# A change to a kernel

A Trainium2 kernel in Tile for eight cores. Each change is traced through the code before it is run; then its result is given, and at the end why.

## The inputs

From the reference program:

~~~python
kernel_name = 'mk_decoder_postln_d1_seqx_r8_ddc8bf'
~~~

The reference program's inputs, by name, type and shape, before any split over the cores:

~~~text
x: bfloat16 [4, 512, 128]
ctx_1024: bfloat16 [4, 77, 128]
L0_attn_W_qkv: bfloat16 [384, 128]
L0_attn_W_o: bfloat16 [128, 128]
L0_xattn_Wq: bfloat16 [128, 128]
L0_xattn_bq: bfloat16 [128]
L0_xattn_Wk: bfloat16 [128, 128]
L0_xattn_bk: bfloat16 [128]
L0_xattn_Wv: bfloat16 [128, 128]
L0_xattn_bv: bfloat16 [128]
L0_xattn_Wo: bfloat16 [128, 128]
L0_xattn_bo: bfloat16 [128]
L0_ffn_Wg: bfloat16 [128, 8]
L0_ffn_W1: bfloat16 [8, 128, 512]
L0_ffn_b1: bfloat16 [8, 512]
L0_ffn_W2: bfloat16 [8, 512, 128]
L0_ffn_b2: bfloat16 [8, 128]
~~~

## The kernel

This version passes the check below. Lines that stand in the diff are not repeated here, as marked.

~~~python
import contextlib
import numpy as np
import concourse.bass as bass
from concourse import mybir
BF = mybir.dt.bfloat16
F32 = mybir.dt.float32
I32 = mybir.dt.int32
ACTF = mybir.ActivationFunctionType
ALU = mybir.AluOpType
AX = mybir.AxisListType
PSUM = bass.MemoryType.PSUM
ET = mybir.EngineType
H, HD, D, E, HID = 16, 8, 128, 8, 512
SK = 77
# ... lines 15 to 20 stand in the diff
        "x": (("core_a", "core_b"), None, None),
        "ctx_1024": (("core_a", "core_b"), None, None),
    }
def _tables():
# ... lines 25 to 38 stand in the diff
        tabf[:, 128 + j] = ((pos % 32) // 8 == j) * HD ** -0.5
    for row in range(16):
        r, j = row // 2, row % 2
        tabf[row, 132] = 4 * (r // 2) + BLKS[r % 2][j]
    return np.ascontiguousarray(tab).astype(ml_dtypes.bfloat16), tabf.astype(np.float32)
def kernel(tc, ins, outs):
    nc = tc.nc
    out = outs[0]
    tab_np, tabf_np = _tables()
    tab_d = nc.inline_tensor(tab_np, name="tab")
    tabf_d = nc.inline_tensor(tabf_np, name="tabf")
# ... lines 50 to 56 stand in the diff
        def fbank(tag, shape, dt=F32, name="f"):
            return ps_f.tile(shape, dt, name=name, tag=tag)
# ... lines 59 to 158 stand in the diff
        nc.gpsimd.tensor_copy(out=pidf[:], in_=pid_i[0:16, :])
        pre = cst.tile([16, 2, 128], BF, name="pre")
        for i, (ct_, add) in enumerate(((-1.0, 0.0), (-3.0, 3.0))):
            a = cst.tile([16, 1], F32, name=f"ordA{i}")
            nc.gpsimd.tensor_scalar(out=a[:], in0=tc_[0:16, :], scalar1=ct_, scalar2=add, op0=ALU.mult, op1=ALU.add)
            b = cst.tile([16, 1], F32, name=f"ordB{i}")
            nc.gpsimd.tensor_scalar(out=b[:], in0=pidf[:], scalar1=2.0, scalar2=a[:], op0=ALU.mult, op1=ALU.add)
            m1 = cst.tile([16, 1], F32, name=f"ordM{i}")
            nc.gpsimd.tensor_scalar(out=m1[:], in0=tabf[0:16, 132:133], scalar1=b[:], scalar2=None, op0=ALU.is_lt)
            pmul(pre[:, i, :], ones[0:16, :], m1[:])
        wgf = cst.tile([128, E], F32, name="wgf")
        nc.gpsimd.tensor_copy(out=wgf[:], in_=wg[:])
        sel = cst.tile([128, 2, 2], BF, name="sel")
# ... lines 172 to 245 stand in the diff
        def heads_out(i):
            pvt, ca, cb, _ = banks[i]
            rl = wk.tile([128, H, 1], F32, name="rl")
            nc.vector.reciprocal(out=rl[:], in_=pvt[:, :, HD:HD + 1])
            at = wk.tile([128, H, HD], BF, name="at")
            nc.vector.tensor_tensor(
                out=at[:], in0=pvt[:, :, 0:HD], in1=rl[:].to_broadcast([128, H, HD]), op=ALU.mult
            )
            mm(cb, at[:].rearrange("p h d -> p (h d)"), ident)
        def guard(pvt, lo, hi, i, n):
            sl = pvt[:, :, lo:hi]
            junk = wk.tile([128, H, hi - lo], BF, name="junk")
            nc.vector.tensor_scalar(
                out=junk[:], in0=sl, scalar1=1e-13, scalar2=0.0, op0=ALU.is_ge, op1=ALU.add, accum_out=good[:, i, n:n + 1]
            )
            nc.vector.tensor_scalar(
                out=junk[:], in0=sl, scalar1=1e13, scalar2=0.0, op0=ALU.is_le, op1=ALU.add,
                accum_out=good[:, i, n + 1:n + 2],
            )
# ... lines 265 to 271 stand in the diff
            mm(ca, woT, aT[:], start=False)
            yield
            sq = wk.tile([128, 128], BF, name="sq")
            nc.scalar.activation(out=sq[:], in_=ca, func=ACTF.Square)
            mm(cb, onesd[:], sq[:])
            caf = wk.tile([128, 128], BF, name="caf")
            nc.vector.tensor_copy(out=caf[:], in_=ca)
            yield
            r = wk.tile([128, 128], F32, name="r")
            nc.scalar.activation(out=r[:], in_=cb, func=ACTF.Ln, bias=epsc[:])
            mm(cb, wqxT, caf[:])
            nc.scalar.activation(out=r[:], in_=r[:], func=ACTF.Exp, scale=-0.5)
            yield
            q = wk.tile([128, 128], F32, name="q")
            nc.vector.tensor_tensor(out=q[:], in0=cb, in1=r[:], op=ALU.mult)
            nc.vector.tensor_scalar(out=qx[i][:], in0=q[:], scalar1=bcf[:, 0:1], scalar2=None, op0=ALU.add)
            yield
            nc.vector.tensor_tensor(out=x1r[i][:], in0=ca, in1=r[:], op=ALU.mult)
            nc.gpsimd.tensor_scalar(
                out=x1r[i][:], in0=x1r[i][:], scalar1=1.0, scalar2=bcf[:, 2:3], op0=ALU.mult, op1=ALU.add
            )
            guard(pvt, HD, HD + 2, i, 0)
        def chain2(i):
            pvt, ca, cb, lgp = banks[i]
            heads_out(i)
            mm(ca, x1r[i][:], identf, stop=False)
            yield
            aT = wk.tile([128, 128], BF, name="aT")
            nc.vector.tensor_copy(out=aT[:], in_=cb)
            mm(ca, aT[:], woxT, start=False)
            yield
            st = wk.tile([128, 6], F32, name="st2")
            nc.vector.bn_stats(out=st[:], in_=ca)
            mv = wk.tile([128, 2], F32, name="mv2")
            nc.vector.bn_aggr(out=mv[:], in_=st[:])
# ... lines 307 to 329 stand in the diff
            s, gp = key
            sc = ps_sc.tile([128, 2, 512], F32, name="sc", tag="sc")
            sc_t[key] = sc
            for gi in range(2):
                g = gp * 2 + gi
                r = slice(32 * g, 32 * g + 32)
                if s in SLOT:
                    ks, qs, _, _ = SLOT[s]
                    mm(sc[:, gi, :], kT[r, ks, :], qbd[r, qs, :, :].rearrange("p j q -> p (j q)"))
                else:
                    for j in range(4):
                        mm(sc[0:SK, gi, j * 128:(j + 1) * 128], kbd[r, j, :], qx[s][r, :], start=(j == 0))
        def X(key):
            s, gp = key
            pr = pp.tile([128, 2, 4, 128], BF, name="pr", tag="pr")
            pr_t[key] = pr
            n = 128 if s in SLOT else SK
            nc.scalar.activation(
# ... lines 348 to 358 stand in the diff
            pr = pr_t.pop(key)
            for gi in range(2):
                for j in range(4):
                    h = (gp * 2 + gi) * 4 + j
                    if s in SLOT:
                        for vslot, blk in SLOT[s][3]:
# ... lines 365 to 379 stand in the diff
        kx0 = cst.tile([128, SK], BF, name="kx0")
        kbd = cst.tile([128, 4, SK], BF, name="kbd")
# ... lines 382 to 401 stand in the diff
                for j in range(4):
                    pmul(kbd[:, j, :], kx0[:], hmask[j])
                nc.vector.tensor_tensor(
# ... lines 405 to 519 stand in the diff
        for i in range(2):
            nc.vector.max(out=mx[:, i, :], in_=lg[:, i, :])
        oh = cst.tile([128, 2, 17], BF, name="oh")
        nc.vector.tensor_tensor(
            out=oh[:, :, 0:16].rearrange("p i (k e) -> p i k e", k=2),
            in0=lg[:].unsqueeze(2).to_broadcast([128, 2, 2, 8]),
            in1=mx[:, :, 0:2].unsqueeze(3).to_broadcast([128, 2, 2, 8]), op=ALU.is_equal,
        )
        gs = cst.tile([128, 2, 2], F32, name="gs")
        nc.vector.tensor_tensor(out=gs[:], in0=good[:, :, 0:2], in1=good[:, :, 2:4], op=ALU.add)
# ... lines 530 to 537 stand in the diff
        nc.vector.tensor_copy(out=ct[:], in_=ct_p)
        call = cst.tile([16, 17], BF, name="call")
        with tc.collective(replica_groups=GROUP, shared_outs=[call[:]], sems=1) as cc:
            (recv,) = cc.sems
            inc = cc.remote_dma_broadcast_einops(call[:], ct[:], remote_sem=recv, repeat="R p f -> S (R p) f")
            cc.wait_inc(recv, inc, acquire=[call[:]])
        dm = cst.tile([128, 2, 8], F32, name="dm")
        nc.vector.tensor_tensor(out=dm[:], in0=mx[:], in1=mx[:, :, 0:1].to_broadcast([128, 2, 8]), op=ALU.subtract)
# ... lines 546 to 553 stand in the diff
        nc.vector.reciprocal(out=thn[:], in_=thn[:])
        ez = cst.tile([128, 2, 8], F32, name="ez")
        nc.vector.scalar_tensor_tensor(out=ez[:], in0=th[:], scalar=1.0, in1=thn[:], op0=ALU.add, op1=ALU.mult)
        z = cst.tile([128, 2, 1], F32, name="z")
        nc.vector.reduce_sum(out=z[:], in_=ez[:], axis=AX.X)
        s2 = cst.tile([128, 2, 1], F32, name="s2")
        nc.vector.tensor_tensor(out=s2[:], in0=ez[:, :, 0:1], in1=ez[:, :, 1:2], op=ALU.add)
        den = cst.tile([128, 2, 1], F32, name="den")
        nc.vector.scalar_tensor_tensor(out=den[:], in0=z[:], scalar=1e-9, in1=s2[:], op0=ALU.mult, op1=ALU.add)
        nc.vector.reciprocal(out=den[:], in_=den[:])
        wts = cst.tile([128, 2, 2], F32, name="wts")
        nc.vector.tensor_tensor(out=wts[:], in0=ez[:, :, 0:2], in1=den[:].to_broadcast([128, 2, 2]), op=ALU.mult)
        wo = cst.tile([128, 2, 2, 8], F32, name="wo")
        nc.vector.tensor_tensor(
            out=wo[:], in0=oh[:, :, 0:16].rearrange("p i (k e) -> p i k e", k=2),
# ... lines 569 to 580 stand in the diff
        tot1 = cst.tile([128, 1, E], F32, name="tot1")
        nc.vector.tensor_scalar(out=tot1[:], in0=cp[:, 2:3, 0:8], scalar1=CAP, scalar2=None, op0=ALU.min)
        p2 = cst.tile([128, 2, 2, 8], F32, name="p2")
        nc.vector.tensor_copy(out=p2[:, :, 0, :], in_=cp[:, 0:2, 0:8])
        nc.vector.tensor_tensor(
            out=p2[:, :, 1, :], in0=cp[:, 0:2, 8:16], in1=tot1[:].to_broadcast([128, 2, 8]), op=ALU.add
        )
        kw = cst.tile([128, 2, 2, 8], F32, name="kw")
# ... lines 589 to 624 stand in the diff
            with tc.collective(replica_groups=GROUP, shared_outs=[dst], sems=1) as cc:
                inc = cc.remote_dma_broadcast_einops(
                    dst, mine[:, i, :], remote_sem=cc.sems[0], repeat="R (t w) d -> S t R (w d)", sizes={"w": 2}
                )
                cc.wait_inc(cc.sems[0], inc, acquire=[dst])
            ev = dst.rearrange("t (b u) f -> t b u f", u=2)
# ... lines 631 to 641 stand in the diff
~~~

## The check

Each version is built for the chip and then run in the instruction-level simulator with its race detector on. The run must end, and the outputs must be finite and agree with the reference within bounds. A version can fail by a data race, a semaphore race, a deadlock, NaN or inf, wrong values, a read of memory that it has not written, or a refusal by the build. The simulator fills memory that was never written with NaN and refuses most reads of bytes that still belong to an earlier tile. Tile gives a tile its slot at its first write; tiles of one tag take their slots in the order in which the code first writes them, while other ready work may be reordered; a deadlock over slots is found when the kernel is built.

## Change 1, to the kernel above

~~~diff
--- before.py
+++ after.py
@@ -15,6 +15,7 @@
 CAP = 256.0
 EPS = 1e-5
 BLKS = ((0, 3), (1, 2))
+XBLK = ((0, 2, 3, 1, 3), (1, 0, 1, 0, 2))
 GROUP = [list(range(8))]
 def input_shard_spec():
     return {
@@ -25,14 +26,14 @@
     import ml_dtypes
     slopes = np.array([(2.0 ** -0.5) ** (i + 1) for i in range(H)])
     pos = np.arange(128)
-    tab = np.zeros((128, 3 * 128 + 4 * 32))
-    tab[:, 0:128] = np.eye(128)
-    tab[:, 128:256] = np.eye(128) - 1.0 / 128
-    tab[:, 256:384] = pos[:, None] <= pos[None, :]
-    for kb in range(4):
+    def weights(kb):
         blk = np.ones((128, H, 2))
         blk[:, :, 0] = np.exp(-slopes[None, :] * (kb * 128 + pos)[:, None])
-        tab[:, 384 + kb * 32:416 + kb * 32] = blk.reshape(128, 32)
+        return blk.reshape(128, 32)
+    none = np.zeros((128, 32))
+    wa = [weights(0), none, weights(1), weights(3), weights(2)]
+    wb = [weights(1), weights(0), weights(0), weights(2), none]
+    tab = np.concatenate([np.eye(128) - 1.0 / 128, *wa, *wb], axis=1)
     tabf = np.zeros((128, 128 + 8))
     tabf[:, 0:128] = np.eye(128)
     for j in range(4):
@@ -50,7 +51,8 @@
     with contextlib.ExitStack() as es:
         cst = es.enter_context(tc.tile_pool(name="cst", bufs=1))
         wk = es.enter_context(tc.tile_pool(name="wk", bufs=2))
-        pp = es.enter_context(tc.tile_pool(name="pp", bufs=4))
+        pp = es.enter_context(tc.tile_pool(name="pp", bufs=6))
+        dram = es.enter_context(tc.tile_pool(name="dram", bufs=1, space=bass.MemoryType.DRAM))
         ps_sc = es.enter_context(tc.tile_pool(name="ps_sc", bufs=2, space=PSUM))
         ps_b = es.enter_context(tc.tile_pool(name="ps_b", bufs=1, space=PSUM))
         ps_f = es.enter_context(tc.tile_pool(name="ps_f", bufs=1, space=PSUM))
@@ -59,100 +61,130 @@
         def mm(o, lhsT, rhs, start=True, stop=True):
             nc.tensor.matmul(o, lhsT=lhsT, rhs=rhs, start=start, stop=stop, skip_group_check=True)
         es.enter_context(tc.manual_schedule(engines={ET.PE, ET.Activation, ET.DVE, ET.SP}))
-        nc.scalar.preload_act_table_set("natural_log_exp_and_others")
-        ident_t = cst.tile([128, 128], BF, name="ident")
-        ident = ident_t[:]
-        nc.gpsimd.memset(ident, 1.0)
-        nc.gpsimd.affine_select(
-            out=ident, in_=ident, pattern=[[1, 128]], compare_op=ALU.is_equal, fill=0.0, base=0, channel_multiplier=-1
-        )
+        xs = cst.tile([128, 4, D], BF, name="xs")
+        nc.sync.dma_start(out=xs[:], in_=ins["x"][:, :, :].rearrange("b (p s) d -> p (b s) d", s=4))
         pid_i = cst.tile([128, 1], I32, name="pid_i")
-        nc.sync.dma_start(out=pid_i[:], in_=nc.partition_id_tensor[:, :].bitcast(I32).to_broadcast([128, 1]))
-        xs = cst.tile([128, 4, D], BF, name="xs")
-        nc.sync.dma_start(out=xs[:], in_=ins["x"][:, :, :].rearrange("b (s p) d -> p (b s) d", p=128))
+        nc.scalar.dma_start(out=pid_i[:], in_=nc.partition_id_tensor[:, :].bitcast(I32).to_broadcast([128, 1]))
         wqkv = cst.tile([128, 3, D], BF, name="wqkv")
         nc.scalar.dma_start(out=wqkv[:], in_=ins["L0_attn_W_qkv"][:, :].rearrange("(p s) d -> p s d", s=3))
+        nc.scalar.preload_act_table_set("natural_log_exp_and_others")
         tabf = cst.tile([128, 136], F32, name="tabf")
-        nc.scalar.dma_start(out=tabf[:], in_=tabf_d[:, :])
-        tab = cst.tile([128, 512], BF, name="tab")
+        nc.sync.dma_start(out=tabf[:], in_=tabf_d[:, :])
+        tab = cst.tile([128, 448], BF, name="tab")
         nc.sync.dma_start(out=tab[:], in_=tab_d[:, :])
-        wx = cst.tile([128, 5, D], BF, name="wx")
-        for i, n in enumerate(("L0_attn_W_o", "L0_xattn_Wo", "L0_xattn_Wk", "L0_xattn_Wv", "L0_xattn_Wq")):
-            nc.gpsimd.dma_start(out=wx[:, i, :], in_=ins[n][:, :])
         cx = cst.tile([SK, D], BF, name="cx")
         nc.sync.dma_start(out=cx[:], in_=ins["ctx_1024"][:, :, :].rearrange("b s d -> (b s) d"))
+        wx = cst.tile([128, 5, D], BF, name="wx")
+        w1 = cst.tile([128, E, HID], BF, name="w1")
+        w2 = cst.tile([128, E, 4, D], BF, name="w2")
+        for q in range(2):
+            nc.sync.dma_start(
+                out=w1[:, 4 * q:4 * q + 4, :], in_=ins["L0_ffn_W1"][4 * q:4 * q + 4, :, :].rearrange("e d h -> d e h")
+            )
         bcol = cst.tile([128, 3], BF, name="bcol")
         for i, n in enumerate(("L0_xattn_bq", "L0_xattn_bk", "L0_xattn_bo")):
             nc.sync.dma_start(out=bcol[:, i:i + 1], in_=ins[n][:].unsqueeze(1))
         bvb = cst.tile([SK, D], BF, name="bvb")
         nc.sync.dma_start(out=bvb[:], in_=ins["L0_xattn_bv"][:].unsqueeze(0).to_broadcast([SK, D]))
-        b1t = cst.tile([128, HID], BF, name="b1t")
-        nc.gpsimd.memset(b1t[:], 0.0)
-        nc.sync.dma_start(out=b1t[0:E, :], in_=ins["L0_ffn_b1"][:, :])
-        w1 = cst.tile([128, E, HID], BF, name="w1")
-        w2 = cst.tile([128, E, 4, D], BF, name="w2")
-        for q in range(2):
-            nc.sync.dma_start(
-                out=w1[:, 4 * q:4 * q + 4, :], in_=ins["L0_ffn_W1"][4 * q:4 * q + 4, :, :].rearrange("e d h -> d e h")
-            )
-        b2t = cst.tile([E, D], BF, name="b2t")
-        nc.sync.dma_start(out=b2t[:], in_=ins["L0_ffn_b2"][:, :])
+        b1t = cst.tile([E, HID], BF, name="b1t")
+        nc.sync.dma_start(out=b1t[:], in_=ins["L0_ffn_b1"][:, :])
         wg = cst.tile([128, E], BF, name="wg")
         nc.sync.dma_start(out=wg[:], in_=ins["L0_ffn_Wg"][:, :])
+        zeros = cst.tile([128, 512], BF, name="zeros")
+        nc.vector.memset(zeros[:], 0.0)
+        ident_t = cst.tile([128, 128], BF, name="ident")
+        ident = ident_t[:]
+        ones = cst.tile([128, 128], BF, name="ones")
+        b2f = cst.tile([128, E, D], BF, name="b2f")
+        row0 = cst.tile([128, 128], BF, name="row0")
+        with tc.manual_schedule(engines={ET.Pool}):
+            nc.gpsimd.memset(ident, 1.0)
+            nc.gpsimd.affine_select(
+                out=ident, in_=ident, pattern=[[1, 128]], compare_op=ALU.is_equal, fill=0.0, base=0,
+                channel_multiplier=-1,
+            )
+            for i, n in enumerate(("L0_attn_W_o", "L0_xattn_Wo", "L0_xattn_Wk", "L0_xattn_Wv", "L0_xattn_Wq")):
+                nc.gpsimd.dma_start(out=wx[:, i, :], in_=ins[n][:, :])
+            nc.gpsimd.memset(ones[:], 1.0)
+            nc.gpsimd.memset(b2f[:], 0.0)
+            nc.gpsimd.memset(row0[:], 0.0)
+            nc.gpsimd.memset(row0[0:1, :], 1.0)
+        nc.sync.dma_start(out=b2f[0:1, :, :], in_=ins["L0_ffn_b2"][:, :].unsqueeze(0))
         for q in range(2):
             nc.sync.dma_start(
                 out=w2[:, 4 * q:4 * q + 4, :, :],
                 in_=ins["L0_ffn_W2"][4 * q:4 * q + 4, :, :].rearrange("e (p c) d -> p e c d", p=128),
             )
-        cmat, tri = tab[:, 128:256], tab[:, 256:384]
-        walibi = tab[:, 384:512].rearrange("p (k h c) -> p k h c", k=4, c=2)
+        cmat = tab[:, 0:128]
         identf = tabf[:, 0:128]
         hmask = [tabf[:, 128 + j:129 + j] for j in range(4)]
+        onesd = cst.tile([128, 128], BF, name="onesd")
+        nc.vector.memset(onesd[:], 1.0 / 128)
+        mhalf = cst.tile([128, 2], F32, name="mhalf")
+        nc.vector.memset(mhalf[:], -0.5)
+        epsc = cst.tile([128, 1], F32, name="epsc")
+        nc.vector.memset(epsc[:], EPS)
+        selA = cst.tile([128, 5, 32], BF, name="selA")
+        selD = cst.tile([128, 5, 32], BF, name="selD")
+        for n in range(5):
+            a, b = (ident[:, 32 * XBLK[t][n]:32 * XBLK[t][n] + 32] for t in range(2))
+            nc.vector.tensor_copy(out=selA[:, n, :], in_=a)
+            nc.vector.tensor_tensor(out=selD[:, n, :], in0=b, in1=a, op=ALU.subtract)
         t_i = cst.tile([128, 1], I32, name="t_i")
         nc.vector.tensor_scalar(out=t_i[:], in0=pid_i[:], scalar1=1, scalar2=None, op0=ALU.bitwise_and)
         tc_ = cst.tile([128, 1], F32, name="tcol")
         nc.vector.tensor_copy(out=tc_[:], in_=t_i[:])
         ncol = cst.tile([128, 1], F32, name="ncol")
         nc.vector.tensor_scalar(out=ncol[:], in0=t_i[:], scalar1=-1.0, scalar2=1.0, op0=ALU.mult, op1=ALU.add)
-        idN = cst.tile([128, 128], BF, name="idN")
-        nc.vector.tensor_scalar(out=idN[:], in0=ident, scalar1=ncol[:], scalar2=None, op0=ALU.mult)
-        idT = cst.tile([128, 128], BF, name="idT")
-        nc.vector.tensor_scalar(out=idT[:], in0=ident, scalar1=tc_[:], scalar2=None, op0=ALU.mult)
-        zeros = cst.tile([128, 128], BF, name="zeros")
-        nc.gpsimd.memset(zeros[:], 0.0)
-        ones = cst.tile([128, 128], BF, name="ones")
-        nc.gpsimd.memset(ones[:], 1.0)
-        onesd = cst.tile([128, 128], BF, name="onesd")
-        nc.gpsimd.memset(onesd[:], 1.0 / 128)
-        nonesd = cst.tile([128, 128], BF, name="nonesd")
-        nc.gpsimd.memset(nonesd[:], -1.0 / 128)
-        mhalf = cst.tile([128, 2], F32, name="mhalf")
-        nc.gpsimd.memset(mhalf[:], -0.5)
-        epsc = cst.tile([128, 1], F32, name="epsc")
-        nc.gpsimd.memset(epsc[:], EPS)
+        sx = cst.tile([128, 5, 32], BF, name="sx")
+        nc.vector.scalar_tensor_tensor(
+            out=sx[:], in0=selD[:], scalar=tc_[:], in1=selA[:], op0=ALU.mult, op1=ALU.add
+        )
+        warm = ps_sc.tile([128, 2, 512], F32, name="warm", tag="sc")
+        for n in range(9):
+            mm(warm[:, n % 2, :], zeros[:, 0:128], zeros[:])
+        xT = cst.tile([128, 5, 128], BF, name="xT")
+        wT = cst.tile([128, 3, 128], BF, name="wT")
+        xa = ps_sc.tile([128, 2, 512], F32, name="xa", tag="sc")
+        xav = xa[:, 0, 0:384].rearrange("d (n j s) -> d n j s", n=3, s=4)
+        for s in range(4):
+            mm(xav[:, :, :, s], xs[:, s, :], sx[:, 0:3, :], start=(s == 0))
+        xb = ps_b.tile([128, 512], F32, name="xb", tag="bk0")
+        xbv = xb[:, 0:256].rearrange("d (n j s) -> d n j s", n=2, s=4)
+        for s in range(4):
+            mm(xbv[:, :, :, s], xs[:, s, :], sx[:, 3:5, :], start=(s == 0))
+        nc.vector.tensor_copy(out=xT[:, 0, :], in_=xa[:, 0, 0:128])
+        nc.scalar.copy(out=xT[:, 1:3, :].rearrange("p s q -> p (s q)"), in_=xa[:, 0, 128:384])
+        tpw = fbank("fA", [128, 3, 128], name="tpw")
+        tpv = tpw[:].rearrange("d s q -> d (s q)").rearrange("d (p s) -> d s p", s=3)
+        for i in range(3):
+            mm(tpv[:, i, :], wqkv[:, i, :], ident, start=(i == 0))
+        nc.vector.tensor_copy(out=wT[:, 0:2, :], in_=tpw[:, 0:2, :])
+        nc.scalar.copy(out=xT[:, 3:5, :].rearrange("p s q -> p (s q)"), in_=xb[:, 0:256])
+        qbd = cst.tile([128, 3, 4, 128], BF, name="qbd")
+        kT = cst.tile([128, 4, 128], BF, name="kT")
+        qb = ps_b.tile([128, 512], F32, name="qb", tag="bk1")
+        qc = fbank("fB", [128, 512], name="qc")
+        mm(qb[:, 0:128], wT[:, 0, :], xT[:, 0, :])
+        mm(qc[:, 0:128], wT[:, 1, :], xT[:, 0, :])
+        mm(qc[:, 128:256], wT[:, 0, :], xT[:, 0, :], start=False)
+        def qmask(slot, src, js):
+            n = js[1] - js[0]
+            nc.vector.tensor_tensor(
+                out=qbd[:, slot, js[0]:js[1], :], in0=src.unsqueeze(1).to_broadcast([128, n, 128]),
+                in1=tabf[:, 128 + js[0]:128 + js[1]].unsqueeze(2).to_broadcast([128, n, 128]), op=ALU.mult,
+            )
+        qmask(0, qb[:, 0:128], (0, 3))
+        nc.scalar.copy(out=kT[:, 0, :], in_=qc[:, 0:128])
+        nc.scalar.activation(out=qbd[:, 0, 3, :], in_=qc[:, 128:256], func=ACTF.Copy, scale=hmask[3])
         def pmul(o, src, col):
             nc.gpsimd.tensor_scalar(out=o, in0=src, scalar1=col, scalar2=0.0, op0=ALU.mult, op1=ALU.add)
-        masks = cst.tile([128, 2, 128], BF, name="masks")
-        antit = cst.tile([128, 128], BF, name="antit")
-        nc.gpsimd.tensor_scalar(out=antit[:], in0=tri, scalar1=-1.0, scalar2=1.0, op0=ALU.mult, op1=ALU.add)
-        pmul(masks[:, 0, :], antit[:], tc_[:])
-        nc.gpsimd.tensor_tensor(out=masks[:, 0, :], in0=masks[:, 0, :], in1=tri, op=ALU.add)
         wt = cst.tile([128, 5, H, 2], BF, name="wt")
-        nc.gpsimd.tensor_copy(out=wt[:, 0:2], in_=walibi[:, 0:2])
+        wtv = wt[:].rearrange("p s h c -> p (s h c)")
+        wtb = cst.tile([128, 160], BF, name="wtb")
+        pmul(wtb[:], tab[:, 288:448], tc_[:])
         va = cst.tile([128, 5, H, HD + 2], BF, name="va")
-        nc.gpsimd.tensor_copy(out=va[:, 0, :, HD:HD + 2], in_=wt[:, 0])
-        pmul(wt[:, 2], walibi[:, 1], tc_[:])
-        pmul(wt[:, 3], walibi[:, 2], ncol[:])
-        pmul(masks[:, 1, :], antit[:], ncol[:])
-        nc.gpsimd.tensor_tensor(out=masks[:, 1, :], in0=masks[:, 1, :], in1=tri, op=ALU.add)
-        wa = cst.tile([128, H, 2], BF, name="wa")
-        pmul(wa[:], walibi[:, 2], tc_[:])
-        wb = cst.tile([128, H, 2], BF, name="wb")
-        pmul(wb[:], walibi[:, 3], ncol[:])
-        nc.gpsimd.tensor_tensor(out=wt[:, 4], in0=wa[:], in1=wb[:], op=ALU.add)
-        nc.gpsimd.tensor_copy(out=va[:, 1:5, :, HD:HD + 2], in_=wt[:, 1:5])
         bcf = cst.tile([128, 3], F32, name="bcf")
-        nc.gpsimd.tensor_copy(out=bcf[:, 0:2], in_=bcol[:, 0:2])
         vx = cst.tile([SK, H, HD + 1], BF, name="vx")
         nc.gpsimd.memset(vx[:, :, HD:HD + 1], 1.0)
         pidf = cst.tile([16, 1], F32, name="pidf")
@@ -172,74 +204,49 @@
         nc.gpsimd.memset(sel[:], 0.0)
         nc.gpsimd.memset(sel[:, 0, 0:1], 1.0)
         nc.gpsimd.memset(sel[:, 1, 1:2], 1.0)
-        nc.gpsimd.tensor_scalar(
-            out=b1t[0:E, :], in0=b1t[0:E, :], scalar1=1.0 / 128, scalar2=0.0, op0=ALU.mult, op1=ALU.add
+        csel = cst.tile([128, E * E], BF, name="csel")
+        nc.gpsimd.memset(csel[:], 0.0)
+        nc.gpsimd.memset(csel[:, 0:E * E:E + 1], -1.0 / 128)
+        tri = cst.tile([128, 128], BF, name="tri")
+        nc.gpsimd.affine_select(
+            out=tri[:], in_=ones[:], pattern=[[1, 128]], compare_op=ALU.is_ge, fill=0.0, base=0, channel_multiplier=-1
         )
-        xT = cst.tile([128, 6, 128], BF, name="xT")
-        wT = cst.tile([128, 3, 128], BF, name="wT")
-        xa = ps_sc.tile([128, 2, 512], F32, name="xa", tag="sc")
-        SEL = (
-            (0, 0, ((0, ident),)),
-            (1, 0, ((0, idN[:]), (1, idT[:]))),
-            (0, 1, ((2, idN[:]), (1, idT[:]))),
-            (1, 1, ((3, idN[:]), (1, idT[:]))),
-            (1, 2, ((1, ident),)),
-            (1, 3, ((3, idN[:]), (2, idT[:]))),
-        )
-        for bank_, col, terms in SEL[0:4]:
-            for n, (s, idm) in enumerate(terms):
-                mm(xa[:, bank_, col * 128:(col + 1) * 128], xs[:, s, :], idm, start=(col == 0 and n == 0))
-        nc.vector.tensor_copy(out=xT[:, 0:2, :].rearrange("p s q -> p (s q)"), in_=xa[:, 0, 0:256])
-        nc.scalar.copy(out=xT[:, 2:4, :].rearrange("p s q -> p (s q)"), in_=xa[:, 1, 0:256])
-        tpw = fbank("fA", [128, 3, 128], name="tpw")
-        tpv = tpw[:].rearrange("d s q -> d (s q)").rearrange("d (p s) -> d s p", s=3)
-        for i in range(3):
-            mm(tpv[:, i, :], wqkv[:, i, :], ident, start=(i == 0))
-        nc.vector.tensor_copy(out=wT[:, 0:2, :], in_=tpw[:, 0:2, :])
-        xb = ps_b.tile([128, 512], F32, name="xb", tag="bk0")
-        for col, (s, idm) in ((0, (1, ident)), (1, (3, idN[:])), (1, (2, idT[:]))):
-            mm(xb[:, col * 128:(col + 1) * 128], xs[:, s, :], idm, start=(col == 0))
-        qbd = cst.tile([128, 3, 4, 128], BF, name="qbd")
-        kT = cst.tile([128, 4, 128], BF, name="kT")
-        qk = ps_sc.tile([128, 2, 512], F32, name="qk", tag="sc")
-        kb_ = ps_b.tile([128, 512], F32, name="kb", tag="bk1")
-        mm(kb_[:, 0:256], wT[:, 1, :], xT[:, 0:2, :])
-        for n in range(2):
-            mm(qk[:, n, 0:256], wT[:, 0, :], xT[:, 2:4, :])
-        def qmask(eng, slot, j):
-            o, src = qbd[:, slot, j, :], qk[:, eng, slot * 128:(slot + 1) * 128]
-            if eng == 0:
-                nc.scalar.activation(out=o, in_=src, func=ACTF.Copy, scale=hmask[j])
-            else:
-                nc.vector.tensor_scalar(out=o, in0=src, scalar1=hmask[j], scalar2=None, op0=ALU.mult)
-        nc.vector.tensor_copy(out=kT[:, 0:2, :].rearrange("p s q -> p (s q)"), in_=kb_[:, 0:256])
-        for j in range(2):
-            qmask(0, 0, j)
-            qmask(1, 0, 2 + j)
-        nc.scalar.copy(out=wT[:, 2, :], in_=tpw[:, 2, :])
-        for j in range(2):
-            qmask(0, 1, j)
-            qmask(1, 1, 2 + j)
-        def scale_v(s5, s):
-            nc.vector.tensor_tensor(
-                out=va[:, s5, :, 0:HD], in0=vp[:, s], in1=wt[:, s5, :, 0:1].to_broadcast([128, H, HD]), op=ALU.mult
-            )
-        def late_setup():
-            nc.vector.tensor_copy(out=xT[:, 4:6, :].rearrange("p s q -> p (s q)"), in_=xb[:, 0:256])
-            for n in range(2):
-                mm(qk[:, n, 256:384], wT[:, 0, :], xT[:, 5, :], start=False)
-            nc.vector.tensor_copy(out=wT[:, 2, :], in_=tpw[:, 2, :])
-            mm(kb_[:, 256:512], wT[:, 1, :], xT[:, 4:6, :], start=False)
-            for n, s in enumerate((0, 1, 4, 5)):
-                mm(vp[:, n], xT[:, s, :], wT[:, 2, :], start=(n == 0))
-        vp = fbank("fB", [128, 4, H, HD], name="vp")
+        def late_setup(step):
+            if step == 0:
+                mm(qc[:, 256:384], wT[:, 1, :], xT[:, 1, :], start=False)
+                mm(qb[:, 128:256], wT[:, 0, :], xT[:, 2, :], start=False)
+                nc.vector.tensor_copy(out=kT[:, 1, :], in_=qc[:, 256:384])
+                qmask(1, qb[:, 128:256], (0, 4))
+                nc.vector.tensor_copy(out=wT[:, 2, :], in_=tpw[:, 2, :])
+                nc.vector.scalar_tensor_tensor(
+                    out=wtv, in0=tab[:, 128:288], scalar=ncol[:], in1=wtb[:], op0=ALU.mult, op1=ALU.add
+                )
+                nc.gpsimd.tensor_copy(out=va[:, :, :, HD:HD + 2], in_=wt[:])
+            elif step == 1:
+                vp = fbank("fA", [128, 4, H, HD], name="vp")
+                for n, s in enumerate((0, 1, 3, 4)):
+                    mm(vp[:, n], xT[:, s, :], wT[:, 2, :], start=(n == 0))
+                nc.vector.tensor_tensor(
+                    out=va[:, 0:4, :, 0:HD], in0=vp[:], in1=wt[:, 0:4, :, 0:1].to_broadcast([128, 4, H, HD]), op=ALU.mult
+                )
+                nc.vector.tensor_tensor(
+                    out=va[:, 4, :, 0:HD], in0=vp[:, 1], in1=wt[:, 4, :, 0:1].to_broadcast([128, H, HD]), op=ALU.mult
+                )
+                mm(qb[:, 256:384], wT[:, 0, :], xT[:, 4, :], start=False)
+                mm(qb[:, 384:512], wT[:, 1, :], xT[:, 4, :], start=False)
+                mm(qc[:, 384:512], wT[:, 1, :], xT[:, 3, :], start=False)
+            elif step == 2:
+                nc.vector.tensor_copy(out=kT[:, 3, :], in_=qb[:, 384:512])
+                qmask(2, qb[:, 256:384], (0, 4))
+                nc.vector.tensor_copy(out=kT[:, 2, :], in_=qc[:, 384:512])
         def bank(i, width):
             t = ps_b.tile([128, 512], F32, name=f"bk{i}", tag=f"bk{i}")
             return t[:, 0:H * width].rearrange("p (h c) -> p h c", h=H), t[:, 160:288], t[:, 288:416], t[:, 416:424]
         good = cst.tile([128, 2, 4], F32, name="good")
         x1r = [cst.tile([128, 128], F32, name=f"x1r{i}") for i in range(2)]
         u = cst.tile([128, 2, 128], BF, name="u")
-        acc = [cst.tile([128, D], F32, name=f"acc{i}") for i in range(2)]
+        x2 = [cst.tile([128, D], F32, name=f"x2{i}") for i in range(2)]
+        x2t = [cst.tile([128, D], F32, name=f"x2t{i}") for i in range(2)]
         qx = [cst.tile([128, 128], BF, name=f"qx{i}") for i in range(2)]
         lg = cst.tile([128, 2, E], F32, name="lg")
         banks = [None, None]
@@ -265,7 +272,7 @@
         def chain1(i):
             pvt, ca, cb, _ = banks[i]
             heads_out(i)
-            mm(ca, cmat, xT[:, 2 if i == 0 else 5, :], stop=False)
+            mm(ca, cmat, xT[:, 0 if i == 0 else 4, :], stop=False)
             yield
             aT = wk.tile([128, 128], BF, name="aT")
             nc.vector.tensor_copy(out=aT[:], in_=cb)
@@ -307,23 +314,22 @@
             rs = wk.tile([128, 1], F32, name="rs")
             nc.vector.tensor_scalar(out=mv[:, 1:2], in0=mv[:, 1:2], scalar1=EPS, scalar2=None, op0=ALU.add)
             nc.gpsimd.tensor_tensor(out=rs[:], in0=mv[:, 1:2], in1=mhalf[:, 0:1], op=ALU.pow)
-            nc.vector.tensor_scalar(out=acc[i][:], in0=ca, scalar1=rs[:], scalar2=None, op0=ALU.mult)
-            yield
-            nc.tensor.transpose(cb, acc[i][:], identf)
+            nc.vector.tensor_scalar(out=x2[i][:], in0=ca, scalar1=rs[:], scalar2=None, op0=ALU.mult)
+            yield
+            nc.tensor.transpose(cb, x2[i][:], identf)
             yield
             nc.vector.tensor_scalar(out=u[:, i, :], in0=cb, scalar1=1.0, scalar2=None, op0=ALU.add)
-            x2t = wk.tile([128, 128], F32, name="x2t")
-            nc.vector.tensor_copy(out=x2t[:], in_=cb)
-            yield
-            mm(lgp, x2t[:], wgf[:])
+            nc.vector.tensor_copy(out=x2t[i][:], in_=cb)
+            yield
+            mm(lgp, x2t[i][:], wgf[:])
             nc.vector.tensor_copy(out=lg[:, i, :], in_=lgp)
             guard(pvt, HD, HD + 1, i, 2)
         SLOT = {
-            "A": (0, 0, masks[:, 0, :], ((0, 0),)),
-            "B": (1, 1, masks[:, 1, :], ((2, 0), (3, 1))),
-            "C": (0, 2, None, ((0, 1),)),
-            "D": (2, 2, None, ((1, 1),)),
-            "E": (3, 2, tri, ((4, 1),)),
+            "A": (0, 0, True, ((0, 0),)),
+            "B": (1, 1, False, ((1, 0), (4, 1))),
+            "C": (0, 2, False, ((0, 1),)),
+            "D": (2, 2, False, ((2, 1),)),
+            "E": (3, 2, True, ((3, 1),)),
         }
         sc_t, pr_t = {}, {}
         def S(key):
@@ -348,11 +354,11 @@
                 out=pr[0:n].rearrange("p a j q -> p a (j q)"), in_=sc_t.pop(key)[0:n], func=ACTF.Exp
             )
         def M(key):
-            mk = SLOT[key[0]][2]
-            if mk is not None:
+            if SLOT[key[0]][2]:
                 flat = pr_t[key][:].rearrange("p a j q -> p (a j) q")
-                nc.vector.tensor_tensor(
-                    out=flat, in0=flat, in1=mk.unsqueeze(1).to_broadcast([128, 8, 128]), op=ALU.mult
+                nc.gpsimd.affine_select(
+                    out=flat, in_=flat, pattern=[[0, 8], [1, 128]], compare_op=ALU.is_ge, fill=0.0, base=0,
+                    channel_multiplier=-1,
                 )
         def P(key):
             s, gp = key
@@ -365,15 +371,6 @@
                             mm(banks[blk][0][:, h, :], pr[:, gi, j, :], va[:, vslot, h, :], start=False, stop=False)
                     else:
                         mm(banks[s][0][:, h, :], pr[0:SK, gi, j, :], vx[:, h, :], start=False, stop=False)
-        w1f = cst.tile([128, E, 4, 128], BF, name="w1f")
-        def fold(e):
-            v = fbank("fA" if e % 2 == 0 else "fB", [128, HID], name="v")
-            mm(v[:], nonesd[:], w1[:, e, :], stop=False)
-            mm(v[:], ident[:, e:e + 1].to_broadcast([128, 128]), b1t[:], start=False)
-            nc.vector.tensor_tensor(
-                out=w1f[:, e].rearrange("d c p -> d p c"), in0=v[:].rearrange("d (p c) -> d p c", c=4),
-                in1=w1[:, e, :].rearrange("d (p c) -> d p c", c=4), op=ALU.add,
-            )
         wxT = cst.tile([128, 5, 128], BF, name="wxT")
         woT, woxT, wkxT, wvxT, wqxT = (wxT[:, i, :] for i in range(5))
         cT = cst.tile([128, SK], BF, name="cT")
@@ -382,20 +379,21 @@
         xt = {}
         def cross_setup(step):
             if step == 0:
-                tx = fbank("fA", [128, 4, 128], name="tx")
+                tx = fbank("fB", [128, 4, 128], name="tx")
                 for i in range(4):
                     mm(tx[:, i, :], wx[:, i, :], cmat if i < 2 else ident, start=(i == 0))
                 nc.vector.tensor_copy(out=wxT[:, 0:4, :], in_=tx[:])
             elif step == 1:
-                tx2 = fbank("fB", [128, 512], name="tx2")
+                tx2 = fbank("fA", [128, 512], name="tx2")
                 mm(tx2[:, 0:SK], cx[:], ident[0:SK, 0:SK])
                 mm(tx2[:, 128:256], wx[:, 4, :], ident, start=False)
                 mm(tx2[:, 256:257], cmat, bcol[:, 2:3], start=False)
                 nc.vector.tensor_copy(out=cT[:], in_=tx2[:, 0:SK])
                 nc.vector.tensor_copy(out=wqxT, in_=tx2[:, 128:256])
                 nc.vector.tensor_copy(out=bcf[:, 2:3], in_=tx2[:, 256:257])
+                nc.gpsimd.tensor_copy(out=bcf[:, 0:2], in_=bcol[:, 0:2])
             elif step == 2:
-                kv = fbank("fA", [128, 512], name="kv")
+                kv = fbank("fB", [128, 512], name="kv")
                 mm(kv[:, 0:SK], wkxT, cT[:])
                 mm(kv[0:SK, 128:256], cT[:], wvxT, start=False)
                 nc.vector.tensor_scalar(out=kx0[:], in0=kv[:, 0:SK], scalar1=bcf[:, 1:2], scalar2=None, op0=ALU.add)
@@ -405,115 +403,148 @@
                     out=vx[:, :, 0:HD], in0=kv[0:SK, 128:256].rearrange("p (h d) -> p h d", h=H),
                     in1=bvb[:].rearrange("p (h d) -> p h d", h=H), op=ALU.add,
                 )
-        SELF = [(s, gp) for s in "ABCED" for gp in range(2)]
+        w1f = cst.tile([128, E, 4, 128], BF, name="w1f")
+        v8 = cst.tile([E, HID], BF, name="v8")
+        vb = cst.tile([128, E, HID], BF, name="vb")
+        fold_t = {}
+        def colsum(e):
+            if e == 0:
+                fold_t["v"] = fbank("fA", [E, HID], name="v")
+            mm(fold_t["v"][:], csel[:, E * e:E * e + E], w1[:, e, :], start=(e == 0), stop=(e == E - 1))
+        def bias_rows():
+            nc.vector.scalar_tensor_tensor(
+                out=v8[:], in0=b1t[:], scalar=1.0 / 128, in1=fold_t["v"][:], op0=ALU.mult, op1=ALU.add
+            )
+            vd = dram.tile([E, HID], BF, name="vd")
+            nc.sync.dma_start(out=vd[:], in_=v8[:])
+            for q in range(2):
+                nc.sync.dma_start(
+                    out=vb[:, 4 * q:4 * q + 4, :], in_=vd[4 * q:4 * q + 4, :].unsqueeze(0).to_broadcast([128, 4, HID])
+                )
+        def fold(e, eng):
+            eng.tensor_tensor(
+                out=w1f[:, e].rearrange("d c p -> d p c"), in0=vb[:, e, :].rearrange("d (p c) -> d p c", c=4),
+                in1=w1[:, e, :].rearrange("d (p c) -> d p c", c=4), op=ALU.add,
+            )
+        SELF = [(s, gp) for s in "ABECD" for gp in range(2)]
         SEQ = SELF + [(0, 0), (0, 1)]
+        LATE = {0: [], 1: [], 2: [0], 3: [2, 1], 4: [3], 5: [4], 6: [5], 7: [6], 8: [7], 9: [8]}
         S(SEQ[0])
+        late_setup(0)
         S(SEQ[1])
-        late_setup()
-        scale_v(0, 0)
         c_lo = c_hi = None
         for n, key in enumerate(SELF):
             X(key)
-            if n == 0:
+            S(SEQ[n + 2])
+            if n in (4, 5, 6, 7):
+                next(c_lo)
+            M(key)
+            if n in (0, 1):
+                late_setup(n + 1)
+            if n == 1:
                 banks[0] = bank(0, HD + 2)
-                mm(banks[0][0], zeros[:], va[:, 0], stop=False)
-            S(SEQ[n + 2])
-            if n in (4, 5, 6, 7, 8):
-                next(c_lo, None)
-            M(key)
-            if n == 0:
-                scale_v(2, 1)
-                scale_v(3, 1)
-                for j in range(4):
-                    qmask(1, 2, j)
-                nc.vector.tensor_copy(out=kT[:, 2:4, :].rearrange("p s q -> p (s q)"), in_=kb_[:, 256:512])
+                mm(banks[0][0], zeros[:, 0:128], va[:, 0], stop=False)
                 banks[1] = bank(1, HD + 2)
-                mm(banks[1][0], zeros[:], va[:, 0], stop=False)
-            if n == 1:
-                scale_v(4, 3)
-                scale_v(1, 2)
-                cross_setup(0)
-            if n in (2, 3):
+                mm(banks[1][0], zeros[:, 0:128], va[:, 0], stop=False)
+            if n in (1, 2, 3):
                 cross_setup(n - 1)
-            P(key)
+            for m in LATE[n]:
+                P(SELF[m])
             if n == 3:
+                P(SELF[3])
+                LATE[4] = []
                 c_lo = chain1(0)
                 next(c_lo)
-            if n in (4, 6, 7, 8):
-                fold((4, 6, 7, 8).index(n))
+            if n in (5, 6, 7, 8):
+                colsum(2 * (n - 5))
+                colsum(2 * (n - 5) + 1)
+            if n == 8:
+                bias_rows()
         for _ in c_lo:
             pass
+        P(SELF[9])
+        c_hi = chain1(1)
+        next(c_hi)
         banks[0] = bank(0, HD + 1)
-        mm(banks[0][0], zeros[0:SK, :], vx[:], stop=False)
-        c_hi = chain1(1)
-        next(c_hi)
+        mm(banks[0][0], zeros[0:SK, 0:128], vx[:], stop=False)
         X((0, 0))
         next(c_hi)
         P((0, 0))
-        fold(4)
-        next(c_hi)
         X((0, 1))
+        next(c_hi)
         next(c_hi)
         P((0, 1))
         next(c_hi)
         S((1, 0))
         S((1, 1))
+        c_lo = chain2(0)
+        next(c_lo)
         for _ in c_hi:
             pass
         banks[1] = bank(1, HD + 1)
-        mm(banks[1][0], zeros[0:SK, :], vx[:], stop=False)
-        c_lo = chain2(0)
-        next(c_lo)
+        mm(banks[1][0], zeros[0:SK, 0:128], vx[:], stop=False)
         X((1, 0))
         next(c_lo)
-        fold(5)
+        next(c_lo)
         P((1, 0))
         X((1, 1))
+        nc.scalar.preload_act_table_set("gelu_apprx_tanh_and_others")
         next(c_lo)
-        fold(6)
         next(c_lo)
         P((1, 1))
-        nc.scalar.preload_act_table_set("gelu_apprx_tanh_and_others")
-        next(c_lo)
         c_hi = chain2(1)
         next(c_hi)
-        hT_t = {}
+        for e in range(5):
+            fold(e, nc.gpsimd)
+        fold(5, nc.vector)
+        hT_t, ys, hp_t = {}, {}, {}
         def L1(i, p):
             hp = ps_sc.tile([128, 2, 4, 128], F32, name="hp", tag="sc")
             for n in range(2):
                 for c in range(4):
                     mm(hp[:, n, c, :], w1f[:, 2 * p + n, c, :], u[:, i, :], start=(c == 0))
+            hp_t[i, p] = hp
+        def G(i, p):
             hT = pp.tile([128, 2, 4, 128], BF, name="hT", tag="hT")
-            nc.scalar.activation(out=hT[:], in_=hp[:], func=ACTF.Gelu_apprx_tanh)
+            nc.scalar.activation(out=hT[:], in_=hp_t.pop((i, p))[:], func=ACTF.Gelu_apprx_tanh)
             hT_t[i, p] = hT
-        ys = {}
+        def open_y(i, h, pool, tag):
+            y = pool.tile([128, 4, D], F32, name=f"y{i}{h}", tag=tag)
+            mm(y[:], row0[:], b2f[:, 4 * h:4 * h + 4, :], stop=False)
+            ys[i, h] = y
         def L2(i, p):
             hT = hT_t.pop((i, p))
             y = ys[i, p // 2]
             for n in range(2):
-                col = (2 * p + n) % 4
                 for c in range(4):
-                    mm(y[:, col, :], hT[:, n, c, :], w2[:, 2 * p + n, c, :], start=(col == 0 and c == 0))
-        def mix(i, p):
-            for n in range(2):
-                e = 2 * p + n
-                nc.vector.scalar_tensor_tensor(
-                    out=acc[i][:], in0=ys[i, p // 2][:, e % 4, :], scalar=comb[:, i, e:e + 1], in1=acc[i][:],
-                    op0=ALU.mult, op1=ALU.add,
-                )
+                    mm(y[:, (2 * p + n) % 4, :], hT[:, n, c, :], w2[:, 2 * p + n, c, :], start=False)
+        def mix(i, e0, n):
+            t = wk.tile([128, n, D], BF, name=f"mix{n}")
+            c0 = e0 % 4
+            nc.vector.tensor_tensor(
+                out=t[:], in0=ys[i, e0 // 4][:, c0:c0 + n, :],
+                in1=comb[:, i, e0:e0 + n].unsqueeze(2).to_broadcast([128, n, D]), op=ALU.mult,
+            )
+            for k in range(n):
+                mm(accp[i], ident, t[:, k, :], start=False)
         L1(0, 0)
-        next(c_hi)
-        fold(7)
+        G(0, 0)
         for _ in c_lo:
             pass
-        ys[0, 0] = ps_b.tile([128, 4, D], F32, name="ylo", tag="bk0")
-        next(c_hi)
+        next(c_hi)
+        open_y(0, 0, ps_b, "bk0")
+        open_y(0, 1, ps_f, "fA")
         L1(0, 1)
+        G(0, 1)
+        fold(6, nc.vector)
+        fold(7, nc.vector)
         next(c_hi)
         L2(0, 0)
         next(c_hi)
+        L1(0, 2)
+        G(0, 2)
+        next(c_hi)
         next(c_hi, None)
-        L1(0, 2)
         for _ in c_hi:
             pass
         mx = cst.tile([128, 2, 8], F32, name="mx")
@@ -530,8 +561,8 @@
         nc.vector.tensor_tensor(out=gs[:, :, 0:1], in0=gs[:, :, 0:1], in1=gs[:, :, 1:2], op=ALU.add)
         nc.vector.tensor_scalar(out=oh[:, :, 16:17], in0=gs[:, :, 0:1], scalar1=95.5, scalar2=None, op0=ALU.is_lt)
         rt = fbank("fB", [128, 512], name="rt")
-        ct_p, cp, cbp = rt[0:2, 16:33], rt[:, 64:160].rearrange("p (i k) -> p i k", i=3), rt[0:E, 160:416]
-        yb = rt[:, 160:416].rearrange("p (i d) -> p i d", i=2)
+        ct_p, cp = rt[0:2, 0:17], rt[:, 32:128].rearrange("p (i k) -> p i k", i=3)
+        accp = [rt[:, 128:256], rt[:, 256:384]]
         for i in range(2):
             mm(ct_p, sel[:, i, :], oh[:, i, :], start=(i == 0), stop=(i == 1))
         ct = cst.tile([2, 17], BF, name="ct")
@@ -546,8 +577,12 @@
         th = cst.tile([128, 2, 8], F32, name="th")
         nc.scalar.activation(out=th[:], in_=dm[:], func=ACTF.Tanh, scale=0.5)
         L2(0, 1)
-        ys[0, 1] = fbank("fA", [128, 4, D], name="ylo2")
         L1(0, 3)
+        G(0, 3)
+        for i in range(2):
+            mm(accp[i], x2t[i][:], identf, start=False)
+        for i in range(2):
+            mm(cp[:, i, 0:16], tri[:], oh[:, i, 0:16], start=False)
         L2(0, 2)
         thn = cst.tile([128, 2, 8], F32, name="thn")
         nc.vector.tensor_scalar(out=thn[:], in0=th[:], scalar1=-1.0, scalar2=1.0, op0=ALU.mult, op1=ALU.add)
@@ -569,12 +604,12 @@
             in1=wts[:].unsqueeze(3).to_broadcast([128, 2, 2, 8]), op=ALU.mult,
         )
         L1(1, 0)
+        G(1, 0)
         L2(0, 3)
-        ys[1, 0] = ps_b.tile([128, 4, D], F32, name="yhi", tag="bk1")
+        open_y(1, 0, ps_b, "bk1")
         L1(1, 1)
+        G(1, 1)
         L2(1, 0)
-        for i in range(2):
-            mm(cp[:, i, 0:16], tri, oh[:, i, 0:16], start=(i == 0), stop=False)
         for i in range(2):
             mm(cp[:, i, 0:16], pre[:, i, :], call[:, 0:16], start=False)
         mm(cp[:, 2, 0:17], ones[0:16, :], call[:], start=False)
@@ -589,36 +624,27 @@
         nc.vector.scalar_tensor_tensor(out=kw[:], in0=p2[:], scalar=CAP, in1=wo[:], op0=ALU.is_le, op1=ALU.mult)
         comb = cst.tile([128, 2, E], F32, name="comb")
         nc.vector.tensor_tensor(out=comb[:], in0=kw[:, :, 0, :], in1=kw[:, :, 1, :], op=ALU.add)
-        combb = cst.tile([128, 2, E], BF, name="combb")
-        nc.vector.tensor_copy(out=combb[:], in_=comb[:])
-        for i in range(2):
-            mm(cbp[:, 128 * i:128 * i + 128], combb[:, i, :], ident, start=(i == 0))
-        cbT = cst.tile([E, 2, 128], BF, name="cbT")
-        nc.vector.tensor_copy(out=cbT[:].rearrange("p i d -> p (i d)"), in_=cbp)
         L1(1, 2)
+        G(1, 2)
+        mix(0, 0, 4)
         L2(1, 1)
-        for i in range(2):
-            mm(yb[:, i, :], cbT[:, i, :], b2t[:], start=(i == 0))
-        for i in range(2):
-            nc.vector.tensor_tensor(out=acc[i][:], in0=yb[:, i, :], in1=acc[i][:], op=ALU.add)
-        for p in range(4):
-            mix(0, p)
+        open_y(1, 1, ps_b, "bk0")
+        mix(0, 4, 4)
         L1(1, 3)
-        ys[1, 1] = fbank("fB", [128, 4, D], name="yhi2")
-        L2(1, 2)
+        G(1, 3)
         every = cst.tile([128, 8, 2 * D], BF, name="every")
         ov = out.rearrange("b (k t w) d -> t b k (w d)", t=64, w=2)
         mine = cst.tile([128, 2, D], BF, name="mine")
         def finish_norm(i):
             st = wk.tile([128, 6], F32, name="st")
-            nc.vector.bn_stats(out=st[:], in_=acc[i][:])
+            nc.vector.bn_stats(out=st[:], in_=accp[i])
             mv = wk.tile([128, 2], F32, name="mv")
             nc.vector.bn_aggr(out=mv[:], in_=st[:])
             rs = wk.tile([128, 1], F32, name="rsf")
             nc.vector.tensor_scalar(out=mv[:, 1:2], in0=mv[:, 1:2], scalar1=EPS, scalar2=None, op0=ALU.add)
             nc.gpsimd.tensor_tensor(out=rs[:], in0=mv[:, 1:2], in1=mhalf[:, 0:1], op=ALU.pow)
             nc.vector.tensor_scalar(
-                out=mine[:, i, :], in0=acc[i][:], scalar1=mv[:, 0:1], scalar2=rs[:], op0=ALU.subtract, op1=ALU.mult
+                out=mine[:, i, :], in0=accp[i], scalar1=mv[:, 0:1], scalar2=rs[:], op0=ALU.subtract, op1=ALU.mult
             )
         def send(i):
             dst = every[64 * i:64 * i + 64]
@@ -631,11 +657,11 @@
             for t in range(2):
                 (nc.sync if t == 0 else nc.scalar).dma_start(out=ov[:, :, BLKS[t][i], :], in_=ev[:, :, t, :])
         finish_norm(0)
-        mix(1, 0)
-        mix(1, 1)
+        mix(1, 0, 4)
+        L2(1, 2)
+        mix(1, 4, 2)
         L2(1, 3)
-        mix(1, 2)
-        mix(1, 3)
+        mix(1, 6, 2)
         finish_norm(1)
         send(0)
         send(1)
~~~

### Trace

1. The hunks, in the diff's order.
   - Constants: `XBLK` is added, and `tab` shrinks to 448 columns (cmat, five `wa`, five `wb`).
   - Pools: `pp` goes to 6 bufs, and a DRAM pool is added.
   - Loads: `xs` becomes `(p s)`. New tiles are `b2f`, `row0`, `zeros` [128,512], `selA`/`selD`/`sx`.
   - Setup in PSUM: `warm`, `xa` (tag sc), `xb` (bk0), `tpw` (fA), `qb` (bk1), `qc` (fB).
   - `late_setup` gets three steps, with `vp` on fA. `x2` takes the place of `acc`, and `x2t` becomes persistent.
   - SLOT is renumbered, and M becomes a Pool `affine_select`.
   - `cross_setup` swaps fA and fB. `colsum`/`bias_rows`/`fold` use fA, DRAM `vd` and `vb`.
   - The self loop is reordered through `LATE`. L1 is split from G, and `open_y` seeds y with b2.
   - `rt` (fB) is re-cut: `ct_p` 0:17, `cp` 32:128, `accp` 128:256 and 256:384. `mix` now accumulates on PE into `accp`, and `finish_norm` reads it.

2. Token layout. `xs[p, s]` is token 4p+s. Selector `ident[:, 32k:32k+32]` picks partitions 32k+j, and column `n*128+4j+s` receives token 128k+4j+s, which is block k in order. The stepped writes `xav[:, :, :, s]` use `start=(s == 0)`. All 128 partitions are written, so all four quadrants of the bank are cleared, and later s find clear bits. Correct.

3. Block roles. `XBLK` gives xT slots for t=0: 0,2,3,1,3; for t=1: 1,0,1,0,2.
   - A uses key and query slot 0: block 0/1 on itself.
   - B uses key xT[1] (2/0) and query xT[2] (3/1).
   - E uses slot 4 (3/2). C uses key 0/1, D uses key 1/0.
   - Values for B: va slot 1 into bank 0 has weight none/weights(0), and va slot 4 into bank 1 has weights(2)/none.
   - Slots 2 and 3 carry weights(1)/weights(0) and weights(3)/weights(2), matching vp indices 2 and 3.
   
   Every query block sees its causal keys once. The `affine_select` keeps q-p >= 0, the old `tri`.

4. Are K and Q present before S? `late_setup(0)` writes `kT[:, 1]` and `qbd[:, 1]` before S(B0) at n=0. `late_setup(2)` at n=1 writes `kT[:, 2]`, `kT[:, 3]` and `qbd[:, 2]`. S(E0) comes at n=2. Closed by `if n in (0, 1): late_setup(n + 1)`.

5. Slots.
   - bk0: xb, bank at n=1, bank after `for _ in c_lo`, y00 after chain2(0) ends, y11 after `mix(0, 0, 4)`.
   - bk1: qb is last read in `late_setup(2)`, before `banks[1] = bank(1, HD + 2)`; later chain1(1) and chain2(1) end before the next tile.
   - fA: tpw (last read in step 0), vp, tx2, v (read at n=8), y01.
   - fB: qc (read in step 2), tx, kv, rt.
   - sc: each L1 is followed by its G, so two slots suffice.
   - pr: at n=3 at most four are alive of six.
   
   No tile waits on work issued later, so no slot deadlock is found.

6. Generators. chain1(0) is stepped at n=3, then n=4..7, reaching its fifth yield, so `qx[0]` exists before S((0,0)) at n=8. chain1(1) is stepped five times before S((1,0)). chain2(0) has five steps before L1(0,0), which writes `u[:, 0, :]`. chain2(1) gets 1, 2, 3, 4, 5 and the final `next(c_hi, None)`. No StopIteration.

7. Bank bits in attention. `mm(banks[0][0], zeros[:, 0:128], va[:, 0], stop=False)` opens 160 columns on all partitions. P then accumulates. chain1's starts in bank 0 come after P(0..3), the last writes to that bank; bank 1's chain starts after `P(SELF[9])`. Closed.

8. FFN. `csel[:, 0:E * E:E + 1]` hits index 9e, column e of group e, so v row e is minus the column mean. `vd` passes through DRAM in a Tile tile, so the read back is ordered. `open_y` starts the whole bank on 128 partitions with b2 from partition 0 (the other rows of `row0` and `b2f` are memset to 0), so L2's `start=False` adds correctly. Operands are legal: Pool touches only SBUF, and DVE ops have one PSUM input each.

9. The `rt` bank. The start there is now only `mm(ct_p, sel[:, i, :], oh[:, i, :], start=(i == 0), stop=(i == 1))` with `ct_p = rt[0:2, 0:17]`: two output partitions. The next writes to `rt` are
   `mm(accp[i], x2t[i][:], identf, start=False)`,
   `mm(cp[:, i, 0:16], tri[:], oh[:, i, 0:16], start=False)`.
   Does the single start clear the bits for all 128 partitions? The Trainium skill's PSUM page says a first matmul clears the bank only over the 32-partition quadrants it writes. M=2 clears partitions 0-31. Quadrants 1 to 3 keep their bits.

10. What bits remain there? The previous fB tile is kv, since colsum moved to fA alone. `mm(kv[:, 0:SK], wkxT, cT[:])` starts on all partitions and sets columns 0-76 in all quadrants. `mm(kv[0:SK, 128:256], cT[:], wvxT, start=False)` has 77 partitions, so it sets columns 128-255 in quadrants 0 to 2. After the `ct_p` start, columns 128-255 remain set on partitions 32-95, and columns 0-76 on 32-127.

11. Consequence. `accp[0]` is exactly columns 128-255. On partitions 32-95 its first matmul adds to what lies there: kv's cross-attention V rows on 32-76 and older bytes above. `cp[:, 0]` (32:48) and most of `cp[:, 1]` (64:80) likewise add to kv's K columns on partitions 32-127. `accp[1]` (256:384) and `cp[:, 2]` (96:113) meet clear bits. The removed code had `start=(i == 0)` on `cp`, covering 128 partitions. Does anything between clear it? From `rt = fbank(...)` to the `accp` seed every line is printed: the `ct` copy, the collective, dm, th, L2(0, 1), L1(0, 3), G. None writes rt with a start. The suspicion stands.

12. Form of the failure. The seed matmul on `accp[0]` must read PSUM bytes that rt has never written and that kv wrote, because the bit is set. The check refuses most reads of bytes that hold an earlier tile's data, and the simulator follows the written-bits. If that refusal did not cover PE accumulation, token values and expert ranks on those partitions would be wrong but finite.

13. Remaining places. `mix` reads `ys` after its L2 pairs: `mix(1, 4, 2)` follows L2(1, 2), `mix(1, 6, 2)` follows L2(1, 3). `finish_norm(0)` reads `accp[0]` after both mixes. Added SBUF is small (vb 8 KiB, b2f 2 KiB, pp a few KiB).

14. Weighing. Schedule, slots and block algebra hold. The one fault is the two-partition start of `rt`, followed by `start=False` writes on 128 partitions over kv's leftover bits. PE order is fixed, so it is met on every schedule, first at the `accp[0]` seed. The forecast is a refused read of another tile's data, with wrong values as the second possibility.

Verdict before the run: it reads memory that it has not written, or goes out of bounds (chance of passing: 20 in 100).

### Result

The version read memory that it had not written, or went out of bounds.

~~~text
concourse.bass_interp.WorkerFailure: Worker process crashed during simulation: 1 (exit code 1), 2 (exit code 1), 3 (exit code 1), 4 (exit code 1), 5 (exit code 1), 6 (exit code 1), 7 (exit code 1), 8 (exit code 1)
Worker 1 raised RuntimeError: Attempt to read data for psum tensor rt_742 (id: 35) accessed memory that's potentially conflicting with
- kv_360 (line 60, id: 18)
(The other workers' errors are in this exception's `raised`, and on stderr.)
~~~

## Trying a fix

Steps 9 to 12 found this fault. In worker 1's message, `rt_742` (id 35) is the tile whose `accp[0]` seed adds where bits survive; `kv_360` (line 60, id 18) is the earlier fB tile. The repair opens `rt` on 128 partitions first; `ct_p` then adds onto zero.

~~~diff
--- before.py
+++ after.py
@@ -564,6 +564,7 @@
         ct_p, cp = rt[0:2, 0:17], rt[:, 32:128].rearrange("p (i k) -> p i k", i=3)
         accp = [rt[:, 128:256], rt[:, 256:384]]
+        mm(rt[:, 0:384], zeros[:, 0:128], zeros[:, 0:384], stop=False)
         for i in range(2):
-            mm(ct_p, sel[:, i, :], oh[:, i, :], start=(i == 0), stop=(i == 1))
+            mm(ct_p, sel[:, i, :], oh[:, i, :], start=False, stop=(i == 1))
         ct = cst.tile([2, 17], BF, name="ct")
         nc.vector.tensor_copy(out=ct[:], in_=ct_p)
~~~

The opening product clears the bank's bits in all four quadrants and writes zeros to columns 0 to 383, which hold `ct_p`, `cp` and both `accp` regions. Every later `start=False` write then adds onto zero. No tile or space is added, and the slot order stays. The remaining risk is a second fault after this point, in the regrouped mixes or the DVE reads of `accp`, which the crash hid. Chance of passing: 85 in 100.

The patched version passed the check.

The pass confirms that opening `rt` on 128 partitions ends the refusal, and it shows no second fault in the regrouped mixes or the reads of `accp`. The patched version was not run on a chip. The patch cures the fault: the bits are cleared and columns 0 to 383 zeroed before any sum. It gives up no part of the change and adds one matmul. The opening product and the `start=False` on `ct_p` were tested only together. Only the first `start=False` write to each region adds onto zero; the writes after it add onto the sums already there.

## Why change 1 failed

The deciding rule is from the Trainium skill's PSUM page: a first matmul clears written-bits over its bank, but only in the 32-partition quadrants it writes.

Before the change, `mm(cp[:, i, 0:16], tri, oh[:, i, 0:16], start=(i == 0), stop=False)` and the `yb` matmul started on 128 partitions. By the skill page, a chip would add stale data to tokens and expert ranks (not run).

The trace in hindsight. The forecast before the first run was right. Steps 9 to 11 decided it, and their figures hold on a recount: 77 rows reach three quadrants, and `accp[1]` and `cp[:, 2]` find clear bits. Step 12 left open a refusal or silent wrong values; the message settles it as a refusal. The patched version's pass supports the slot, generator and block checks in steps 2 to 8 in simulation. No second fault showed.

To carry over. When a change regroups several accumulators in one PSUM bank and drops a start, check that the remaining first matmul writes every 32-partition quadrant that later `start=False` matmuls use, and which bits the bank's previous tile left set.
